# A change to a kernel

A Trainium2 kernel in raw Bass. Each change is traced through the code before it is run; then its result is given, and at the end why.

## The inputs

The reference program's inputs, by name, type and shape:

~~~text
x: float32 [16, 128, 256]
ctx_2048: float32 [16, 128, 256]
mask_BxS2_bf1: bool [16, 128]
mask_Bx1xSxS2_ff0: float32 [16, 1, 128, 128]
mask_BxS2_ik0: int32 [16, 128]
L0_xattn_ln1_w: float32 [256]
L0_xattn_ln1_b: float32 [256]
L0_xattn_q_w: float32 [256, 256]
L0_xattn_q_b: float32 [256]
L0_xattn_k_w: float32 [256, 256]
L0_xattn_k_b: float32 [256]
L0_xattn_v_w: float32 [256, 256]
L0_xattn_v_b: float32 [256]
L0_xattn_cproj_w: float32 [256, 256]
L0_xattn_cproj_b: float32 [256]
L0_xattn_ln2_w: float32 [256]
L0_xattn_ln2_b: float32 [256]
L0_xattn_fc_w: float32 [256, 1024]
L0_xattn_fc_b: float32 [1024]
L0_xattn_proj_w: float32 [1024, 256]
L0_xattn_proj_b: float32 [256]
L1_xattn_Wq: float32 [256, 256]
L1_xattn_bq: float32 [256]
L1_xattn_Wk: float32 [256, 64]
L1_xattn_bk: float32 [64]
L1_xattn_Wv: float32 [256, 64]
L1_xattn_bv: float32 [64]
L1_xattn_Wo: float32 [256, 256]
L1_xattn_bo: float32 [256]
L1_xattn_gamma: float32 [256]
L1_xattn_beta: float32 [256]
L2_xattn_q_w: float32 [256, 256]
L2_xattn_q_b: float32 [256]
L2_xattn_kv_w: float32 [256, 512]
L2_xattn_kv_b: float32 [512]
L2_xattn_out_w: float32 [256, 256]
L2_xattn_out_b: float32 [256]
L2_xattn_postnorm_w: float32 [256]
L2_xattn_mlp_w1: float32 [256, 1024]
L2_xattn_mlp_b1: float32 [1024]
L2_xattn_mlp_w2: float32 [1024, 256]
L2_xattn_mlp_b2: float32 [256]
L3_xattn_Wq: float32 [256, 256]
L3_xattn_Wk: float32 [256, 256]
L3_xattn_Wv: float32 [256, 256]
L3_xattn_Wo: float32 [256, 256]
L3_xattn_ln_gamma: float32 [256]
L3_xattn_ln_beta: float32 [256]
L3_xattn_gate: float32 [1]
~~~

## The kernel

This version passes the check below. Parts that the changes do not touch are left out, as marked.

~~~python
from contextlib import ExitStack
import numpy as np
import concourse.bass as bass
from concourse import mybir
B = 16
T = 128
D = 256
DT = D // 128
INNER = 4 * D
FT = INNER // 128
G = 2
GT = G * T
GROUPS = B // G
BIG = 3.0e38
LARGEST = float(np.finfo(np.float32).max)
PR = 96
ROWS = 97
# ... lines 18 to 20 left out
    def __init__(self, name, heads, head, kv_heads, key_tiles, unit, scale, eps, ln_x=False, ln_c=False,
                 load_ct=False, store_ct=False, mlp=False, float_mask=False):
        self.name, self.heads, self.head, self.kv_heads = name, heads, head, kv_heads
        self.key_tiles, self.unit, self.scale, self.eps = key_tiles, unit, scale, eps
        self.ln_x, self.ln_c, self.load_ct, self.store_ct = ln_x, ln_c, load_ct, store_ct
        self.mlp, self.float_mask = mlp, float_mask
        self.group = heads // kv_heads
        self.kc = kv_heads * head
        self.k_rows, self.k_tiles = min(self.kc, 128), -(-self.kc // 128)
        self.units = [(b, h) for b in range(G) for h in range(0, heads, unit)]
# ... lines 31 to 36 left out
LAYERS = [
# ... lines 38 to 42 left out
ITERS = GROUPS * len(LAYERS)
# ... lines 44 to 56 left out
def layer_of(i):
    return LAYERS[i // GROUPS]
# ... lines 59 to 119 left out
    total, done, at, low, placed = sum(c for _, c in work), 0.0, 0, {}, {}
# ... lines 121 to 127 left out
        at = min(max(at, want, low), places - 1)
# ... lines 129 to 132 left out
class Signal:
    def __init__(self, sem, step=1):
        self.sem, self.step, self.count, self.risen = sem, step, {}, set()
    def plan(self, keys):
        for key in keys:
            assert key not in self.count, key
            self.count[key] = len(self.count) + 1
    def rise(self, key):
        assert key in self.count and key not in self.risen, key
        self.risen.add(key)
        return self.sem, self.step
    def at(self, key):
        return self.step * self.count[key]
def xattn_program(nc, ins, out):
# ... lines 147 to 149 left out
    with ctx:
        def sb(name, shape, dt=F32):
            return ctx.enter_context(nc.sbuf_tensor(name, shape, dt))
# ... lines 153 to 155 left out
        def signal(name, step=1):
            signals.append(Signal(ctx.enter_context(nc.semaphore(name)), step))
            return signals[-1]
        def f32(ap):
            return ap.bitcast(F32)
        def repeat(ap, n):
            return ap.unsqueeze(1).broadcast_to([ap.shape[0], n, ap.shape[1]])
        def flat(ap):
            return ap.rearrange("p a b -> p (a b)")
        BIG_COLS, SMALL_COLS = 4 * DT * D + 2 * DT * INNER, 4 * DT * D
        w_big = [sb(f"w_big_{x}", [128, BIG_COLS], F32R) for x in ("hi", "lo")]
        w_small = [sb(f"w_small_{x}", [128, SMALL_COLS], F32R) for x in ("hi", "lo")]
        stacks = [sb(f"stacks{s}", [128, 48 * GT], BF16) for s in range(2)]
        VALUES = 2 * G * 16 * 17 + 24
        values = [sb(f"values{s}", [128, VALUES]) for s in range(2)]
        probs = sb("probs", [128, 4, 512])
# ... lines 172 to 180 stand in the diff
        x_hi, x_lo = (sb(f"x_{x}", [128, DT, GT], F32R) for x in ("hi", "lo"))
        c_hi, c_lo = (sb(f"c_{x}", [128, DT, GT], F32R) for x in ("hi", "lo"))
        p_hi, p_lo = (sb(f"p_{x}", [128, DT, GT], F32R) for x in ("hi", "lo"))
        hid_hi, hid_lo = (sb(f"hid_{x}", [128, FT, GT], F32R) for x in ("hi", "lo"))
        t32 = [sb(f"t32_{s}", [128, DT, GT]) for s in range(4)]
# ... lines 186 to 188 left out
        m_neg = sb("m_neg", [128, 2, 8])
        m_parts = sb("m_parts", [128, 2, 128], BF16)
        m_rows = sb("m_rows", [128, 2, 128], BF16)
        r_inv = sb("r_inv", [128, 2, 8])
        stats = {f: sb(f"stats_{f}", [128, G, 6]) for f in "xp"}
        moments = {f: sb(f"moments_{f}", [128, G, 2]) for f in "xp"}
        variance = {f: sb(f"variance_{f}", [128, G]) for f in "xp"}
        rstd = {f: sb(f"rstd_{f}", [128, G]) for f in "xp"}
        minus_half = sb("minus_half", [128, G])
# ... lines 198 to 204 stand in the diff
        rows.update({("L2", x): rows["L0", x] for x in ("v", "o", "m")})
        rows.update({("L1", x): sb(f"row_L1_{x}", [128, LAYERS[1].kc if x == "v" else D])
                     for x in ("v", "o", "gamma", "beta")})
        cols = {layer.name: sb(f"cols_{layer.name}", [128, 12 + FT]) for layer in LAYERS}
# ... lines 209 to 211 left out
        mask_f = heads_out[1][0:B, 0, 0:T]
# ... lines 213 to 215 left out
        ps_a = [ctx.enter_context(nc.psum_tensor(f"ps_a{i}", [128, 512], F32)) for i in range(2)]
        ps_b = [ctx.enter_context(nc.psum_tensor(f"ps_b{i}", [128, 512], F32)) for i in range(2)]
# ... lines 218 to 226 left out
        units = [(i, b, h0) for i in range(ITERS) for b, h0 in layer_of(i).units]
        N = len(units)
        first_unit = [units.index((i,) + layer_of(i).units[0]) for i in range(ITERS)]
        last_unit = [first_unit[i] + len(layer_of(i).units) - 1 for i in range(ITERS)]
        before = {i: [key for key, _ in side_work(i)] for i in (-2, -1)}
# ... lines 232 to 236 left out
        side = before[-2] + before[-1] + [key for n in range(N) for h in range(2) for key in beside[n, h]] + behind
        def in_psum(key):
            return key[0] in ("F", "V", "TX", "TC", "Q", "K", "TO", "M", "O", "TL") or key[0:2] == ("W", "L3")
        uses = [key for key in side if in_psum(key) and not (key[0] == "M" and key[2] == 1)]
        use_of = {key: n for n, key in enumerate(uses)}
# ... lines 242 to 250 stand in the diff
        halves = [(n, f) for n in range(N) for f in range(2)]
        chunk_keys = [key for key in side if key[0] == "W"]
        of_layer = {layer.name: [("W",) + c for c in CHUNKS[layer.name]] for layer in LAYERS}
# ... lines 254 to 263 left out
            return (i, layer.key_tiles - 1, len(K_SLOTS) - 1) if layer.float_mask else (i, "bias")
# ... lines 265 to 274 left out
        def att_bank(key):
            return ps_d[att_use_of[key] % 2]
# ... lines 277 to 283 stand in the diff
        tanh_ready.plan(["gate"])
        const_loaded = signal("const_loaded", 16)
        const_loaded.plan(["u8", "i32", "gate"])
        bias_stored = signal("bias_stored", 16)
        bias_stored.plan(["bias", "ok"])
# ... lines 289 to 310 left out
        y_stored = [signal(f"y_stored{s}", 16) for s in range(2)]
        spread_ready = {f: signal(f"spread_ready_{f}") for f in "xp"}
# ... lines 313 to 320 stand in the diff
        lo_ready = signal("lo_ready")
        p0_ready = signal("p0_ready")
# ... lines 323 to 326 left out
        gamma_done = signal("gamma_done")
        y_scaled = signal("y_scaled")
        a_full, a_out, m_ready = signal("a_full"), signal("a_out"), signal("m_ready")
        b_full, b_out = signal("b_full"), signal("b_out")
        mt_full, mt_out = signal("mt_full"), signal("mt_out")
        pv_full, pv_out = signal("pv_full"), signal("pv_out")
        ot_full, ot_out = signal("ot_full"), signal("ot_out")
        step_sem = ctx.enter_context(nc.semaphore("vector_step"))
        steps = {"n": 0}
        s_full.plan([key for key in side if in_psum(key) and not (key[0] == "M" and key[2] == 0)])
# ... lines 337 to 344 left out
        w_lo.plan([key for key in chunk_keys if not low_by_dve(key)])
        w_lo_dve.plan([key for key in chunk_keys if low_by_dve(key) and key[1] != "L3"])
# ... lines 347 to 351 left out
        for f in "xp":
            for g in (spread_ready, rstd_ready, norm_ready):
                g[f].plan(normed[f])
# ... lines 355 to 362 stand in the diff
        ct_stored.plan([(i, x) for i in range(ITERS) if layer_of(i).store_ct for x in ("hi", "lo")])
        residual_ready.plan([key[1] for key in side if key[0] == "RB"])
        mlp_bias_added.plan([key[1] for key in side if key[0] == "MB"])
        for i in range(ITERS):
# ... lines 367 to 370 left out
            for k in range(layer.key_tiles):
                k_written[s][k].plan([i])
                k_stacked[s].plan([(i, k, n) for n in range(len(K_SLOTS))])
            if not layer.float_mask:
                k_stacked[s].plan([(i, "bias")])
# ... lines 376 to 382 stand in the diff
            of = w_big if layer.mlp else w_small
            return [t[:, start:start + tiles * width].rearrange("p (k n) -> p k n", k=tiles) for t in of]
        def q_stack(i):
            layer = layer_of(i)
            return stacks[i % 2][:, 0:layer.heads * GT].rearrange("p (h t) -> p h t", t=GT)
        def k_stack(i):
            layer = layer_of(i)
            first, n = layer.heads, layer.key_tiles * layer.kv_heads
            return stacks[i % 2][:, first * GT:(first + n) * GT].rearrange("p (k h t) -> p k h t", k=layer.key_tiles,
                                                                           t=GT)
        def value_columns(i):
            layer = layer_of(i)
# ... lines 395 to 400 stand in the diff
            return values[i % 2][:, first:first + 32]
        def by_head(ap, layer):
# ... lines 403 to 422 left out
        def homes(key, part):
# ... lines 424 to 430 left out
            to = weight(matrix, layer)[part][:, tile, :]
# ... lines 432 to 434 left out
        def turned_homes(key, part):
# ... lines 436 to 438 left out
            for into in range(DT):
                of = d[:, 128 * into:128 * into + 128]
                if matrix in ("q", "k"):
                    n = 128 // layer.head
                    to = by_dimension(weight(matrix, layer)[part][:, into, :], layer.heads)
# ... lines 444 to 476 left out
        for layer in LAYERS:
# ... lines 478 to 480 left out
        with nc.Block() as block:
# ... lines 482 to 531 left out
                            sp.wait_ge(bias_stored.sem, bias_stored.at("ok"))
# ... lines 533 to 564 left out
                sp.wait_ge(const_ready.sem, const_ready.at("ok"))
# ... lines 566 to 599 left out
            def _(pe):
# ... lines 601 to 619 left out
                def transposed_projection(key, matrix, source, tiles, rows_n):
                    d = take(key)
                    hi, lo = weight(matrix, layer_of(key[1]))
                    for t in range(tiles):
                        cut = slice(rows_n * t, rows_n * t + rows_n)
# ... lines 625 to 628 left out
                def projection(key, matrix, source, width):
                    d = take(key)
                    hi, lo = weight(matrix, layer_of(key[1]))
                    for b in range(G):
                        cut = slice(b * T, b * T + T)
# ... lines 634 to 646 left out
                def side_step(key):
# ... lines 648 to 695 left out
                    elif kind == "F":
# ... lines 697 to 703 left out
                        for j in range(2):
                            cut = slice((2 * c + j) * 128, (2 * c + j) * 128 + 128)
# ... lines 706 to 709 left out
                    elif kind == "M":
# ... lines 711 to 716 left out
                        cut = slice(b * T, b * T + T)
# ... lines 718 to 729 left out
                def scores_for_maxima(n, f):
                    i, b, h0 = units[n]
                    layer, s, cut = layer_of(i), i % 2, slice(b * T, b * T + T)
                    U, KT = layer.unit, layer.key_tiles
# ... lines 734 to 741 stand in the diff
                        pe.wait_ge(a_out.sem, a_out.at((n - 1, f)))
                    for j in range(U // 2):
                        h = h0 + f * (U // 2) + j
# ... lines 745 to 748 left out
                    last.then_inc(*a_full.rise((n, f)))
                def turn_maxima(n):
                    pe.wait_ge(m_ready.sem, m_ready.at(n))
                    d = att_take(("MT", n))
                    nc.tensor.transpose(d[:, 0:64].bitcast(BF16), m_parts[:, n % 2, :], ident_b[:]).then_inc(
# ... lines 754 to 777 stand in the diff
                    layer, KT = layer_of(i), layer_of(i).key_tiles
                    if n == first_unit[i]:
# ... lines 780 to 783 left out
                    pe.wait_ge(b_out.sem, b_out.at((n, 1)))
# ... lines 785 to 793 left out
                    last.then_inc(*pv_full.rise(n))
                def turn_outputs(n):
                    pe.wait_ge(pv_out.sem, pv_out.at(n))
# ... lines 797 to 799 left out
                    last.then_inc(*ot_full.rise(n))
                pe.wait_ge(eye_ready.sem, eye_ready.at("eye"))
                for key in before[-2] + before[-1]:
                    side_step(key)
                for f in range(2):
# ... lines 805 to 811 stand in the diff
                            scores_for_maxima(n + 1, f)
# ... lines 813 to 819 stand in the diff
                        weighted_values(n - 1)
                    if n < N:
# ... lines 822 to 826 left out
            def _(act):
# ... lines 828 to 832 left out
                def evacuate(key, layer, w_col=None, b_col=None):
                    to = temp(key)
# ... lines 835 to 837 left out
                    if w_col is None:
                        nc.scalar.activation(flat(to[:]), d[:], ACT.Copy).then_inc(*left(key))
                        return
                    c = cols[layer.name]
                    for kt in range(DT):
                        last = nc.scalar.activation(
                            to[:, kt, :], d[:, kt * GT:kt * GT + GT], ACT.Identity,
                            scale=c[:, w_col + kt:w_col + kt + 1],
                            bias=c[:, b_col + kt:b_col + kt + 1] if b_col is not None else 0.0)
                    last.then_inc(*left(key))
                def side_step(key):
                    kind, i = key[0], key[1]
                    if kind == "W":
                        layer = LAYERS[int(key[1][1])]
                        scale = layer.scale if key[2] == "q" else 1.0
# ... lines 853 to 883 left out
                    elif kind in ("Q", "K"):
# ... lines 885 to 893 left out
                        for t in range(tiles):
                            last = nc.scalar.activation(
                                parts[n % 2][0:rows_n, 0, t, :], d[0:rows_n, t * GT:t * GT + GT], ACT.Identity,
                                bias=cols[layer.name][0:rows_n, col + t:col + t + 1] if layer.name != "L3" else 0.0)
# ... lines 898 to 902 left out
                    elif kind == "F":
# ... lines 904 to 908 left out
                        for j in range(2):
                            col = F_COL + 2 * c + j
                            last = nc.scalar.activation(temp(key)[:, j, :], d[:, j * GT:(j + 1) * GT],
                                                        ACT.Gelu_apprx_tanh,
                                                        bias=cols[layer_of(i).name][:, col:col + 1])
# ... lines 914 to 916 left out
                def load_x(i):
                    if i > 0:
                        act.wait_ge(s_full.sem, s_full.at(("TX", i - 1)))
                    if i >= GROUPS:
                        act.wait_ge(y_stored[i % 2].sem, y_stored[i % 2].at(i - GROUPS))
                    act.dma_start(x_in[:], tokens(x_dram[i // GROUPS], i)).then_inc(*x_loaded.rise(i))
                def load_c(i):
                    if i in c_loaded.count:
# ... lines 925 to 931 stand in the diff
                        g = i % GROUPS
                        act.wait_ge(s_full.sem, s_full.at(("V", i - 1, 0)))
                        act.wait_ge(ct_stored.sem, ct_stored.at((GROUPS - 1, "lo")))
                        for n, (x, t) in enumerate((("hi", c_hi), ("lo", c_lo))):
                            act.dma_start(f32(flat(t[:])), ct_dram[g, n, :, :]).then_inc(*ct_loaded.rise((i, x)))
                def load_mask(i):
# ... lines 938 to 944 stand in the diff
                            *mask_loaded[i % 2].rise(i))
                def load_residual(i):
# ... lines 947 to 950 left out
                    if i >= GROUPS:
                        act.wait_ge(y_stored[i % 2].sem, y_stored[i % 2].at(i - GROUPS))
                    act.dma_start(x_tok[i % 2][:], tokens(x_dram[i // GROUPS], i)).then_inc(
                        *residual_loaded[i % 2].rise(i))
                def load_columns(layer):
                    g = cols_loaded[layer.name]
# ... lines 957 to 962 stand in the diff
                act.wait_ge(eye_ready.sem, eye_ready.at("half"))
                nc.scalar.activation(act_spare[:, 1:2], minus_half[:, 0:1], ACT.Exp)
# ... lines 965 to 974 left out
                load_columns(LAYERS[3])
                act.wait_ge(*last_low(LAYERS[0], ("o",)))
                for n in range(N + 1):
                    if n == first_unit[11]:
# ... lines 979 to 993 stand in the diff
                                load_residual(units[n][0] - 1)
                            if real(units[n][0] + 1):
                                load_mask(units[n][0] + 1)
                    if n:
                        act.wait_ge(pv_full.sem, pv_full.at(n - 1))
# ... lines 999 to 1004 stand in the diff
                load_residual(ITERS - 1)
                for key in behind:
                    side_step(key)
            @block.vector
            def _(dve):
# ... lines 1010 to 1014 left out
                def tick():
                    steps["n"] += 1
                    return step_sem, 1
                def here():
                    dve.wait_ge(step_sem, steps["n"])
                def norm_stats(f, i, source, eps, square):
                    for b in range(G):
                        nc.vector.bn_stats(out=stats[f][:, b, :], in_=source[:, b, :]).then_inc(*tick())
                    here()
                    for b in range(G):
                        nc.vector.bn_aggr(out=moments[f][:, b, :], in_=stats[f][:, b, :]).then_inc(*tick())
                    here()
                    if square:
                        nc.vector.tensor_tensor(out=variance[f][:], in0=moments[f][:, :, 0], in1=moments[f][:, :, 0],
                                                op=ALU.mult).then_inc(*tick())
                        here()
                        nc.vector.scalar_tensor_tensor(
                            out=variance[f][:], in0=moments[f][:, :, 1], scalar=eps, in1=variance[f][:], op0=ALU.add,
                            op1=ALU.add).then_inc(*spread_ready[f].rise(i))
                    else:
                        nc.vector.tensor_scalar(variance[f][:], moments[f][:, :, 1], eps, None, ALU.add).then_inc(
# ... lines 1036 to 1050 left out
                def side_step(key):
                    kind, i = key[0], key[1]
                    if kind == "W" and key[1] == "L3":
                        scale = LAYERS[3].scale if key[2] == "q" else 1.0
# ... lines 1055 to 1061 left out
                    elif kind == "W" and low_by_dve(key):
                        dve.wait_ge(w_hi.sem, w_hi.at(key))
                        scale = LAYERS[int(key[1][1])].scale if key[2] == "q" else 1.0
# ... lines 1065 to 1087 left out
                    elif kind in ("Q", "K"):
# ... lines 1089 to 1095 left out
                        for t in range(tiles):
# ... lines 1097 to 1105 left out
                            if t < tiles - 1:
                                last.then_inc(*tick())
# ... lines 1108 to 1113 left out
                    elif kind == "V":
                        layer, k = layer_of(i), key[2]
                        if i >= 2 and k == 0:
                            dve.wait_ge(pv_full.sem, pv_full.at(last_unit[i - 2]))
                        to = value_columns(i)
                        if i % GROUPS < 2 and layer.name != "L3" and k == 0:
                            nc.vector.memset(to[:, :, :, layer.head:layer.head + 1], 1.0).then_inc(*tick())
# ... lines 1121 to 1123 left out
                        for b in range(G):
# ... lines 1125 to 1131 left out
                            if b < G - 1:
                                last.then_inc(*tick())
                        last.then_inc(*left(key))
                    elif kind == "MK":
                        s = i % 2
# ... lines 1137 to 1146 stand in the diff
                        if layer.name == "L3":
                            dve.wait_ge(residual_loaded[s].sem, residual_loaded[s].at(i))
                            d = full(key)
                            for b in range(G):
# ... lines 1151 to 1154 left out
                                if b < G - 1:
                                    last.then_inc(*tick())
# ... lines 1157 to 1161 left out
                        nc.vector.tensor_tensor(out=flat(h[:]), in0=d[:], in1=flat(h[:]), op=ALU.add).then_inc(*left(key))
# ... lines 1163 to 1173 left out
                    elif kind == "M" and key[2] == 1:
# ... lines 1175 to 1177 left out
                        nc.vector.tensor_tensor(out=flat(h[:]), in0=d[:], in1=flat(h[:]), op=ALU.add).then_inc(*left(key))
                def maxima(n):
                    i, b, h0 = units[n]
# ... lines 1181 to 1206 stand in the diff
                        nc.vector.tensor_reduce(
                            out=m_neg[:, p, f * (U // 2):(f + 1) * (U // 2)],
                            in_=ps_a[f][:].rearrange("p (h k) -> p h k", h=U // 2), axis=AX.X, op=ALU.max,
                            negate=True).then_inc(*a_out.rise((n, f)))
                    dve.wait_ge(a_out.sem, a_out.at((n, 1)))
                    nc.vector.tensor_copy(m_parts[:, p, 0:U], m_neg[:, p, 0:U]).then_inc(*tick())
                    here()
                    nc.vector.tensor_tensor(out=m_parts[:, p, 8:8 + U], in0=m_neg[:, p, 0:U], in1=m_parts[:, p, 0:U],
                                            op=ALU.subtract).then_inc(*m_ready.rise(n))
                def divide(n):
                    i, b, h0 = units[n]
                    layer = layer_of(i)
                    U, HD = layer.unit, layer.head
                    if n == first_unit[i] and i >= 2:
                        dve.wait_ge(s_full.sem, s_full.at(("TO", i - 2)))
                    if n == first_unit[i] and i == 1:
                        dve.wait_ge(bias_stored.sem, bias_stored.at("ok"))
                    dve.wait_ge(ot_full.sem, ot_full.at(n))
                    d = att_bank(("OT", n))[:, 0:U * 32].rearrange("p (h e) -> p h e", e=32)
                    nc.vector.reciprocal(r_inv[:, n % 2, 0:U].unsqueeze(2), d[:, :, HD:HD + 1]).then_inc(*tick())
                    here()
                    nc.vector.tensor_tensor(
                        out=by_head(heads_out[i % 2][:, b, h0 * HD:(h0 + U) * HD], layer), in0=d[:, :, 0:HD],
                        in1=r_inv[:, n % 2, 0:U].unsqueeze(2).broadcast_to([128, U, HD]), op=ALU.mult).then_inc(
                        *ot_out.rise(n))
                def clear_and_mask():
                    for s in range(2):
                        nc.vector.memset(values[s][:], 0.0).then_inc(*cleared.rise(f"v{s}"))
                    nc.vector.memset(m_parts[:], 0.0).then_inc(*cleared.rise("no_max"))
                    for s in range(2):
                        nc.vector.memset(f32(stacks[s][:, 32 * GT:48 * GT]), 0.0).then_inc(*cleared.rise(f"k{s}"))
                    for s in range(2):
# ... lines 1239 to 1245 stand in the diff
                        *const_ready.rise("select"))
                    dve.wait_ge(const_loaded.sem, const_loaded.at("gate"))
                    nc.vector.tensor_copy(mask_f, mask_u8).then_inc(*const_ready.rise("mask_f"))
                    dve.wait_ge(const_ready.sem, const_ready.at("mask_f"))
                    nc.vector.tensor_reduce(out=key_ok[:, 1:2], in_=mask_f, axis=AX.X, op=ALU.add).then_inc(
                        *const_ready.rise("count"))
                    nc.vector.tensor_scalar(mask_b[:, 0, :], mask_f, 0.0, -BIG, ALU.is_equal, ALU.mult).then_inc(
                        *const_ready.rise("bias0"))
                    nc.vector.tensor_scalar(mask_b[:, 1, :], mask_i32, 0.0, -BIG, ALU.is_equal, ALU.mult).then_inc(
                        *const_ready.rise("bias1"))
                    dve.wait_ge(const_ready.sem, const_ready.at("bias1"))
                    nc.vector.reciprocal(key_ok[:, 2:3], key_ok[:, 1:2]).then_inc(*const_ready.rise("inverse"))
                    dve.wait_ge(const_ready.sem, const_ready.at("inverse"))
                    nc.vector.tensor_scalar(key_ok[:, 0:1], key_ok[:, 2:3], 0.0, 1.0, ALU.mult, ALU.add).then_inc(
                        *const_ready.rise("ok"))
                def scale_query_bias(layer):
                    dve.wait_ge(*all_columns(layer))
                    q = cols[layer.name][:, Q_COL:Q_COL + DT]
                    nc.vector.tensor_scalar(q, q, layer.scale, None, ALU.mult).then_inc(
                        *vectors_ready.rise(layer.name))
                def later_vectors():
                    scale_query_bias(LAYERS[1])
                    dve.wait_ge(factor_loaded.sem, factor_loaded.at("ok"))
                    dve.wait_ge(tanh_ready.sem, tanh_ready.at("gate"))
                    nc.vector.tensor_scalar(gate[:, 2:2 + B], gate[:, 2:2 + B], gate[:, 1:2], None,
                                            ALU.mult).then_inc(*const_ready.rise("factors"))
# ... lines 1272 to 1278 left out
                    side_step(key)
                maxima(0)
                for n in range(N + 2):
                    if n == first_unit[1]:
                        later_vectors()
                    if n == first_unit[12]:
                        scale_query_bias(LAYERS[2])
                    if n + 1 < N:
                        maxima(n + 1)
                    for h in range(2):
# ... lines 1289 to 1295 left out
            def _(pool):
# ... lines 1297 to 1300 left out
                def low_half(key, hi, lo):
                    pool.wait_ge(hi_ready.sem, hi_ready.at(key))
                    nc.gpsimd.tensor_tensor(out=lo, in0=temp(key)[:], in1=f32(hi), op=ALU.subtract).then_inc(
                        *lo_ready.rise(key))
                def side_step(key):
# ... lines 1306 to 1320 left out
                    elif kind == "F":
                        cut = slice(2 * key[2], 2 * key[2] + 2)
                        low_half(key, hid_hi[:, cut, :], hid_lo[:, cut, :])
                    elif kind in ("Q", "K"):
                        layer, n = layer_of(i), projected.index(key)
                        rows_n, tiles = (128, DT) if kind == "Q" else (layer.k_rows, layer.k_tiles)
                        pool.wait_ge(p1_ready.sem, p1_ready.at(key))
                        nc.gpsimd.tensor_tensor(out=parts[n % 2][0:rows_n, 2, 0:tiles, :],
# ... lines 1329 to 1339 stand in the diff
                            pool.wait_ge(*all_columns(layer))
                        to = x_tok[s]
                        if layer.name == "L2":
                            to = norm
# ... lines 1344 to 1348 left out
                        nc.gpsimd.tensor_tensor(out=to[:], in0=x_tok[s][:], in1=repeat(rows[layer.name, "o"][:], G),
                                                op=ALU.add).then_inc(*residual_ready.rise(i))
                    elif kind == "O" and layer_of(i).name != "L3":
                        power("p", i)
                    elif kind == "NP" and layer_of(i).float_mask:
                        pool.wait_ge(norm_ready["p"].sem, norm_ready["p"].at(i))
                        nc.gpsimd.tensor_tensor(out=norm[:], in0=norm[:], in1=repeat(rows["L1", "gamma"][:], G),
                                                op=ALU.mult).then_inc(*gamma_done.rise(i))
                        pool.wait_ge(gamma_done.sem, gamma_done.at(i))
                        nc.gpsimd.tensor_tensor(out=norm[:], in0=norm[:], in1=repeat(rows["L1", "beta"][:], G),
                                                op=ALU.add).then_inc(*y_scaled.rise(i))
                    elif kind == "MB":
                        s = i % 2
                        pool.wait_ge(norm_ready["p"].sem, norm_ready["p"].at(i))
# ... lines 1363 to 1368 stand in the diff
                nc.gpsimd.affine_select(out=ident[:], in_=ident[:], compare_op=ALU.not_equal, fill=1.0, base=0,
                                        pattern=[[-1, 128]], channel_multiplier=1).then_inc(*eye_ready.rise("eye"))
# ... lines 1371 to 1377 stand in the diff
                    side_step(key)
def kernel(**inputs):
# ... lines 1380 to 1395 left out
~~~

## The check

Each version is built for the chip and then run in the instruction-level simulator with its race detector on. The run must end, and the outputs must be finite and agree with the reference within bounds. A version can fail by a data race, a semaphore race, a deadlock, NaN or inf, wrong values, a read of memory that it has not written, or a refusal by the build. The simulator fills memory that was never written with NaN and refuses most reads of bytes that still belong to an earlier tile.

## Change 1, to the kernel above

~~~diff
--- before.py
+++ after.py
@@ -172,9 +172,7 @@
         x_in = sb("x_in", [128, G, D])
         c_tok = sb("c_tok", [128, G, D])
         mask_tok = [sb(f"mask_tok{s}", [128, G, T]) for s in range(2)]
-        MASK_COL = DT * (2 * D + 2 * LAYERS[1].kc)
-        mask_hi, mask_lo = ([t[:, MASK_COL + s * GT:MASK_COL + (s + 1) * GT].rearrange("p (b k) -> p b k", b=G)
-                             for s in range(2)] for t in w_small)
+        z_odd = sb("z_odd", [128, 512])
         x_tok = [sb(f"x_tok{s}", [128, G, D]) for s in range(2)]
         norm = sb("norm", [128, G, D])
         heads_out = [sb(f"heads_out{s}", [128, G, D]) for s in range(2)]
@@ -198,7 +196,6 @@
         spare = sb("spare", [128, 1])
         act_spare = sb("act_spare", [128, 2])
         ident = sb("ident", [128, 128])
-        ident_r = sb("ident_r", [128, 128], F32R)
         ident_b = sb("ident_b", [128, 128], BF16)
         select = sb("select", [128, 8, 128], BF16)
         rows = {("L0", x): sb(f"row_{x}", [128, D]) for x in ("v", "o", "m")}
@@ -242,9 +239,11 @@
         projected = [key for key in side if key[0] in ("Q", "K")]
         temps = [key for key in side if key[0] in ("TX", "TC", "TO", "TL", "F", "Q", "K")]
         temp_of = {key: n for n, key in enumerate(temps)}
+        def is_masked(n):
+            return 0 <= n < N and layer_of(units[n][0]).float_mask
         att_uses = []
         for n in range(N + 2):
-            att_uses += [("MT", n)] if n < N else []
+            att_uses += [("MT", n)] if n < N and not is_masked(n) else []
             att_uses += [("OT", n - 2)] if n >= 2 else []
             att_uses += [("PV", n - 1)] if 1 <= n <= N else []
         att_use_of = {key: n for n, key in enumerate(att_uses)}
@@ -277,7 +276,7 @@
         eye_ready = signal("eye_ready")
         eye_ready.plan(["zero", "half", "eye"])
         const_ready = signal("const_ready")
-        const_ready.plan(["eye_b", "eye_r", "select", "mask_f", "count", "bias0", "bias1", "inverse", "ok", "factors"])
+        const_ready.plan(["eye_b", "select", "mask_f", "count", "bias0", "bias1", "inverse", "ok", "factors"])
         cleared = signal("cleared")
         cleared.plan(["no_max", "v0", "v1", "k0", "k1", "one0", "one1"])
         tanh_ready = signal("tanh_ready")
@@ -313,8 +312,8 @@
         rstd_ready = {f: signal(f"rstd_ready_{f}") for f in "xp"}
         norm_ready = {f: signal(f"norm_ready_{f}") for f in "xp"}
         mask_clamped = signal("mask_clamped")
-        mask_hi_ready = signal("mask_hi_ready")
-        mask_lo_ready = signal("mask_lo_ready")
+        z_less = [signal(f"z_less{f}") for f in range(2)]
+        bias_cleared = signal("bias_cleared")
         s_full = signal("s_full")
         s_out = [signal(f"s_out{i}") for i in range(2)]
         hi_ready = signal("hi_ready")
@@ -355,8 +354,11 @@
         masked = [i for i in range(ITERS) if layer_of(i).float_mask]
         for i in masked:
             mask_loaded[i % 2].plan([i])
-        for g in (mask_clamped, mask_hi_ready, mask_lo_ready, gamma_done, y_scaled):
+        for g in (mask_clamped, gamma_done, y_scaled):
             g.plan(masked)
+        for g in z_less:
+            g.plan([n for n in range(N) if is_masked(n)])
+        bias_cleared.plan(range(2))
         x_loaded.plan(range(ITERS))
         c_loaded.plan([i for i in range(ITERS) if not layer_of(i).load_ct])
         ct_loaded.plan([(i, x) for i in range(ITERS) if layer_of(i).load_ct for x in ("hi", "lo")])
@@ -376,7 +378,9 @@
             y_stored[s].plan([i])
         for g in (a_full, a_out, b_full, b_out):
             g.plan(halves)
-        for g in (m_ready, mt_full, mt_out, pv_full, pv_out, ot_full, ot_out):
+        for g in (m_ready, mt_full, mt_out):
+            g.plan([n for n in range(N) if not is_masked(n)])
+        for g in (pv_full, pv_out, ot_full, ot_out):
             g.plan(range(N))
         def weight(key, layer):
             start, tiles, width = layer.place[key]
@@ -395,6 +399,10 @@
             n = G * layer.key_tiles
             return values[i % 2][:, 0:n * layer.kv_heads * (layer.head + 1)].rearrange(
                 "p (g h e) -> p g h e", g=n, e=layer.head + 1)
+        def z_half(n, f):
+            if n % 2:
+                return z_odd[:] if f else flat(c_tok[:])
+            return f32(stacks[units[n][0] % 2][:, (40 + 4 * f) * GT:(44 + 4 * f) * GT])
         def stationary_values(i, block, h):
             layer = layer_of(i)
             first = (block * layer.kv_heads + h) * (layer.head + 1)
@@ -734,8 +742,8 @@
                     if n == first_unit[i] and f == 0:
                         pe.wait_ge(q_stacked[s].sem, q_stacked[s].at((i, 2)))
                         pe.wait_ge(k_stacked[s].sem, k_stacked[s].at(last_key_load(i)))
-                        if layer.float_mask:
-                            pe.wait_ge(mask_lo_ready.sem, mask_lo_ready.at(i))
+                        if i - GROUPS in masked and i < 2 * GROUPS + 2:
+                            pe.wait_ge(bias_cleared.sem, bias_cleared.at(s))
                         if i < 2:
                             pe.wait_ge(cleared.sem, cleared.at("one1"))
                     if n >= 1:
@@ -754,24 +762,27 @@
                         *mt_full.rise(n))
                 def scores_less_maxima(n):
                     i, b, h0 = units[n]
-                    layer, s, cut = layer_of(i), i % 2, slice(b * T, b * T + T)
+                    layer, cut = layer_of(i), slice(b * T, b * T + T)
                     pe.wait_ge(mt_out.sem, mt_out.at(n))
                     for f in range(2):
                         if n >= 1:
                             pe.wait_ge(b_out.sem, b_out.at((n - 1, f)))
                         d = ps_b[f]
-                        if layer.float_mask:
-                            for j, m in enumerate((mask_hi[s], mask_lo[s])):
-                                nc.tensor.matmul(d[:], m[:, b, :], repeat(ident_r[:], 4), start=j == 0, stop=False,
-                                                 skip_group_check=True)
                         for j in range(4):
                             u, k = (j, f) if layer.key_tiles == 2 else (4 * f + j, 0)
                             to = d[:, j * T:(j + 1) * T]
                             nc.tensor.matmul(to, k_stack(i)[0:ROWS, k, (h0 + u) // layer.group, cut],
-                                             q_stack(i)[0:ROWS, h0 + u, cut], start=not layer.float_mask, stop=False,
-                                             skip_group_check=layer.float_mask)
-                            last = nc.tensor.matmul(to, select[:, u, :], m_rows[:, n % 2, :], start=False, stop=True,
-                                                    skip_group_check=layer.float_mask)
+                                             q_stack(i)[0:ROWS, h0 + u, cut], start=True, stop=False)
+                            last = nc.tensor.matmul(to, select[:, u, :], m_rows[:, n % 2, :], start=False, stop=True)
+                        last.then_inc(*b_full.rise((n, f)))
+                def turn_scores(n):
+                    for f in range(2):
+                        if n >= 1:
+                            pe.wait_ge(b_out.sem, b_out.at((n - 1, f)))
+                        pe.wait_ge(z_less[f].sem, z_less[f].at(n))
+                        for j in range(4):
+                            last = nc.tensor.transpose(ps_b[f][:, j * T:(j + 1) * T],
+                                                       z_half(n, f)[:, j * T:(j + 1) * T], ident[:])
                         last.then_inc(*b_full.rise((n, f)))
                 def weighted_values(n):
                     i, b, h0 = units[n]
@@ -805,7 +816,7 @@
                     scores_for_maxima(0, f)
                 pe.wait_ge(const_ready.sem, const_ready.at("select"))
                 for n in range(N + 2):
-                    if n < N:
+                    if n < N and not is_masked(n):
                         turn_maxima(n)
                     if n + 1 < N:
                         for f in range(2):
@@ -813,7 +824,10 @@
                     if n < N:
                         for key in beside[n, 0]:
                             side_step(key)
-                        scores_less_maxima(n)
+                        if is_masked(n):
+                            turn_scores(n)
+                        else:
+                            scores_less_maxima(n)
                     if n >= 2:
                         turn_outputs(n - 2)
                     if 1 <= n <= N:
@@ -925,7 +939,7 @@
                         if i - 1 in c_loaded.count:
                             act.wait_ge(s_full.sem, s_full.at(("TC", i - 1)))
                         elif i:
-                            act.wait_ge(a_out.sem, a_out.at((last_unit[masked[-1]], 1)))
+                            act.wait_ge(b_full.sem, b_full.at((last_unit[masked[-1]], 0)))
                         act.dma_start(c_tok[:], tokens(ins["ctx_2048"], i)).then_inc(*c_loaded.rise(i))
                 def load_ct(i):
                     if layer_of(i).load_ct:
@@ -938,7 +952,6 @@
                     if layer_of(i).float_mask:
                         if i - 2 in masked:
                             act.wait_ge(a_out.sem, a_out.at((last_unit[i - 2], 1)))
-                            act.wait_ge(mask_lo_ready.sem, mask_lo_ready.at(i - 2))
                         g = i % GROUPS
                         act.dma_start(mask_tok[i % 2][:], ins["mask_Bx1xSxS2_ff0"].rearrange("b o q k -> b (o q) k")[
                             g * G:g * G + G, :, :].rearrange("b q k -> q b k")).then_inc(
@@ -957,6 +970,12 @@
                     for n, (to, of) in enumerate(column_loads(layer)):
                         with nc.allow_non_contiguous_dma(reason="a few hundred elements, once in a layer"):
                             act.dma_start(to, of).then_inc(*g.rise(n))
+                def maxima_less_scores(n):
+                    act.wait_ge(a_out.sem, a_out.at((n, 1)))
+                    for j in range(4):
+                        z = z_half(n, 1)[:, j * T:(j + 1) * T]
+                        last = nc.scalar.activation(z, z, ACT.Identity, scale=-1.0, bias=m_neg[:, n % 2, 4 + j:5 + j])
+                    last.then_inc(*z_less[1].rise(n))
                 load_columns(LAYERS[0])
                 act.wait_ge(const_loaded.sem, const_loaded.at("gate"))
                 nc.scalar.activation(gate[:, 1:2], gate[:, 0:1], ACT.Tanh).then_inc(*tanh_ready.rise("gate"))
@@ -979,15 +998,17 @@
                         act.wait_ge(v_bias_stored.sem, v_bias_stored.at("v"))
                         act.wait_ge(mlp_bias_added.sem, mlp_bias_added.at(GROUPS - 1))
                         load_columns(LAYERS[2])
-                    if n < N:
+                    if n < N and not is_masked(n):
                         act.wait_ge(mt_full.sem, mt_full.at(n))
                         nc.scalar.activation(m_rows[:, n % 2, :], att_bank(("MT", n))[:, 0:64].bitcast(BF16),
                                              ACT.Copy).then_inc(*mt_out.rise(n))
+                    if n < N:
                         for key in beside[n, 0]:
                             side_step(key)
                         for f in range(2):
                             act.wait_ge(b_full.sem, b_full.at((n, f)))
-                            nc.scalar.activation(probs[:, (2 * n + f) % 4, :], ps_b[f][:], ACT.Exp).then_inc(
+                            nc.scalar.activation(probs[:, (2 * n + f) % 4, :], ps_b[f][:], ACT.Exp,
+                                                 scale=-1.0 if is_masked(n) and f else 1.0).then_inc(
                                 *b_out.rise((n, f)))
                         if n == first_unit[units[n][0]]:
                             if real(units[n][0] - 1):
@@ -999,6 +1020,8 @@
                         width = layer_of(units[n - 1][0]).unit * 32
                         nc.scalar.activation(o_t[:, (n - 1) % 2, 0:width], att_bank(("PV", n - 1))[:, 0:width],
                                              ACT.Copy).then_inc(*pv_out.rise(n - 1))
+                    if is_masked(n + 1):
+                        maxima_less_scores(n + 1)
                     if n < N:
                         for key in beside[n, 1]:
                             side_step(key)
@@ -1137,10 +1160,6 @@
                         dve.wait_ge(mask_loaded[s].sem, mask_loaded[s].at(i))
                         nc.vector.tensor_scalar(mask_tok[s][:], mask_tok[s][:], -BIG, None, ALU.max).then_inc(
                             *mask_clamped.rise(i))
-                        if i - 2 in masked:
-                            dve.wait_ge(b_full.sem, b_full.at((last_unit[i - 2], 1)))
-                        dve.wait_ge(mask_clamped.sem, mask_clamped.at(i))
-                        nc.vector.tensor_copy(mask_hi[s][:], mask_tok[s][:]).then_inc(*mask_hi_ready.rise(i))
                     elif kind == "O":
                         layer, s = layer_of(i), i % 2
                         h = x_tok[s]
@@ -1181,26 +1200,22 @@
                     layer = layer_of(i)
                     U, p = layer.unit, n % 2
                     if layer.float_mask:
-                        dve.wait_ge(a_full.sem, a_full.at((n, 1)))
-                        nc.vector.tensor_copy(spare[:], minus_half[:, 0:1])
-                        junk = c_tok[:].rearrange("p a b -> p (a b)").bitcast(BF16)
-                        for u in range(U):
-                            last = nc.vector.tensor_tensor_reduce(
-                                out=junk[:, u * T:(u + 1) * T], in0=ps_a[u // 4][:, u % 4 * T:(u % 4 + 1) * T],
-                                in1=mask_tok[i % 2][:, b, :], scale=1.0, scalar=-LARGEST, op0=ALU.add, op1=ALU.max,
-                                accum_out=m_neg[:, p, u:u + 1])
-                            if u == U // 2 - 1:
-                                last.then_inc(*a_out.rise((n, 0)))
-                            elif u < U - 1:
-                                last.then_inc(*tick())
-                        last.then_inc(*a_out.rise((n, 1)))
-                        dve.wait_ge(a_out.sem, a_out.at((n, 1)))
-                        nc.vector.tensor_scalar(m_parts[:, p, 0:U], m_neg[:, p, 0:U], -1.0, None, ALU.mult).then_inc(
-                            *tick())
-                        here()
-                        nc.vector.scalar_tensor_tensor(
-                            out=m_parts[:, p, 8:8 + U], in0=m_neg[:, p, 0:U], scalar=-1.0, in1=m_parts[:, p, 0:U],
-                            op0=ALU.mult, op1=ALU.subtract).then_inc(*m_ready.rise(n))
+                        if n == first_unit[i]:
+                            dve.wait_ge(mask_clamped.sem, mask_clamped.at(i))
+                        if is_masked(n - 2):
+                            dve.wait_ge(b_full.sem, b_full.at((n - 2, 1)))
+                        for f in range(2):
+                            dve.wait_ge(a_full.sem, a_full.at((n, f)))
+                            nc.vector.tensor_copy(spare[:], minus_half[:, 0:1])
+                            for j in range(4):
+                                u = 4 * f + j
+                                last = nc.vector.tensor_tensor_reduce(
+                                    out=z_half(n, f)[:, j * T:(j + 1) * T], in0=ps_a[f][:, j * T:(j + 1) * T],
+                                    in1=mask_tok[i % 2][:, b, :], scale=1.0, scalar=-LARGEST, op0=ALU.add,
+                                    op1=ALU.max, accum_out=m_neg[:, p, u:u + 1])
+                                if j < 3:
+                                    last.then_inc(*tick())
+                            last.then_inc(*a_out.rise((n, f)))
                         return
                     for f in range(2):
                         dve.wait_ge(a_full.sem, a_full.at((n, f)))
@@ -1239,7 +1254,6 @@
                         nc.vector.memset(stacks[s][PR:PR + 1, 0:16 * GT], 1.0).then_inc(*cleared.rise(f"one{s}"))
                     dve.wait_ge(eye_ready.sem, eye_ready.at("eye"))
                     nc.vector.tensor_copy(ident_b[:], ident[:]).then_inc(*const_ready.rise("eye_b"))
-                    nc.vector.tensor_copy(ident_r[:], ident[:]).then_inc(*const_ready.rise("eye_r"))
                     nc.vector.tensor_tensor(
                         out=select[:], in0=ident[:, 0:8].unsqueeze(2).broadcast_to([128, 8, 128]),
                         in1=ident[:, 8:16].unsqueeze(2).broadcast_to([128, 8, 128]), op=ALU.add).then_inc(
@@ -1329,11 +1343,6 @@
                                                 in0=temp(key)[0:rows_n, 0:tiles, :],
                                                 in1=parts[n % 2][0:rows_n, 1, 0:tiles, :],
                                                 op=ALU.subtract).then_inc(*parts_ready.rise(key))
-                    elif kind == "MK":
-                        s = i % 2
-                        pool.wait_ge(mask_hi_ready.sem, mask_hi_ready.at(i))
-                        nc.gpsimd.tensor_tensor(out=mask_lo[s][:], in0=mask_tok[s][:], in1=f32(mask_hi[s][:]),
-                                                op=ALU.subtract).then_inc(*mask_lo_ready.rise(i))
                     elif kind == "RB":
                         layer, s = layer_of(i), i % 2
                         if i % GROUPS == 0:
@@ -1363,6 +1372,11 @@
                         nc.gpsimd.tensor_tensor(out=x_tok[s][:], in0=x_tok[s][:],
                                                 in1=repeat(rows[layer_of(i).name, "m"][:], G), op=ALU.add).then_inc(
                             *mlp_bias_added.rise(i))
+                def scores_less_maxima(n):
+                    pool.wait_ge(a_out.sem, a_out.at((n, 0)))
+                    z = z_half(n, 0).rearrange("p (h k) -> p h k", h=4)
+                    nc.gpsimd.tensor_tensor(out=z, in0=z, in1=m_neg[:, n % 2, 0:4].unsqueeze(2).broadcast_to(
+                        [128, 4, T]), op=ALU.subtract).then_inc(*z_less[0].rise(n))
                 nc.gpsimd.memset(ident[:], 0.0).then_inc(*eye_ready.rise("zero"))
                 nc.gpsimd.memset(minus_half[:], -0.5).then_inc(*eye_ready.rise("half"))
                 pool.wait_ge(eye_ready.sem, eye_ready.at("half"))
@@ -1371,7 +1385,14 @@
                 for key in before[-2] + before[-1]:
                     side_step(key)
                 for n in range(N):
+                    for s in range(2):
+                        if n == first_unit[2 * GROUPS - 1 + s]:
+                            pool.wait_ge(b_full.sem, b_full.at((n - 1, 1)))
+                            nc.gpsimd.memset(stacks[s][PR:PR + 1, 40 * GT:48 * GT], 0.0).then_inc(
+                                *bias_cleared.rise(s))
                     for h in range(2):
+                        if h == 0 and is_masked(n + 1):
+                            scores_less_maxima(n + 1)
                         for key in beside[n, h]:
                             side_step(key)
                 for key in behind:
~~~

### Trace

1. Hunks in order.
- 172: mask_hi/mask_lo views of w_small go; z_odd [128,512] fp32 arrives.
- 198: ident_r goes.
- 242: is_masked; MT leaves att_uses for masked units.
- 277, 313, 355, 376: "eye_r" and two mask signals go; z_less[0..1] and bias_cleared arrive; m_ready, mt_full, mt_out skip masked units.
- 395: z_half names stacks columns 40 to 48 (even n), c_tok and z_odd (odd n).
- 734, 754, 805, 813: PE waits bias_cleared; turn_scores transposes z into ps_b.
- 925, 938: the c_tok load waits b_full; the mask load drops one wait.
- 957, 979, 999: ACT forms m - z, and Exp gets scale -1.
- 1137, 1181, 1239: DVE drops mask_hi, writes z and drops ident_r.
- 1329, 1363, 1371: Pool drops mask_lo, forms z - m and clears row 96.

2. Space and shapes. z_odd adds 2048 bytes per partition and ident_r returns 512, so growth is 1536. Hidden allocations prevent an exact total. A z half in stacks is 4*256 = 1024 bf16, which is 512 fp32; c_tok flattened is 2*256 = 512. Each transpose is [128,128] fp32 against fp32 `ident`, and four fill 2 KiB, one bank. All z operands touched by Pool are in SBUF. The Trainium skill's PSUM page bars Pool from PSUM, and Pool touches none here.

3. Arithmetic. DVE writes z = score + mask and m = max into m_neg, not negated. Pool: z - m, Exp scale 1. ACT: `scale=-1.0, bias=m_neg[...4 + j...]` gives m - z, and Exp with -1 restores z - m. Pool covers heads 0 to 3 and ACT heads 4 to 7, matching f = 0 and 1. With masks clamped to -3e38, a fully masked row gives z near m, finite. The transpose turns [query, key] into [key, query], the old orientation of ps_b. The precision of ps_a depends on matmul lines left out; it waits for all q and k stack loads.

4. Does z overwrite live keys? Masked i are 8 to 15. The old MASK_COL region and the 40-column start suit L1 stacks below column 40; L1's head counts are left out. For the first masked unit, i = 8 uses stacks[0], last read for i = 6. DVE waits `a_full.at((n, f))`, and PE issued those scores after all its reads of that stack for i = 6; the tensor page states that matmuls complete in program order. i = 9 against i = 7 closes likewise.

5. Reuse of z. maxima(n) waits `b_full.at((n - 2, 1))` when n-2 is masked. That increment follows turn_scores(n-2), which waited both z_less signals. So z and m_neg[:, n%2] are free of Pool, ACT and PE readers. At the first unmasked unit after L1 this wait is absent from the DVE path. Can m_neg be overwritten early? Its a_full(n) comes from PE trip n-1, after turn_scores(n-2) in trip n-2, so z_less(n-2) is already met. Closed.

6. Back to L2. Columns 40 to 48, row 96, held zero and now hold z. Pool at n = first_unit[15] waits b_full(last_unit[14],1) and clears stacks[0]; at first_unit[16] it waits b_full(last_unit[15],1) and clears stacks[1]. PE tests `i - GROUPS in masked and i < 2 * GROUPS + 2`, so i = 16 waits value 1 and i = 17 waits value 2. Scores of i = 16 are issued on PE trip last_unit[15], while clear 0 needs only last_unit[14]: no cycle. Clear 1 needs b_full(last_unit[15],1), which needs clear 0 only. Rows 0 to 95 come from the key loads. Their wait and the bias columns are in omitted lines, so nothing printed shows an overlap.

7. c_tok. Unit counts per iteration are even because G = 2, so last_unit[15] is odd and its f = 0 half is c_tok. The load waits exactly `b_full.at((last_unit[masked[-1]], 0))`. Could this wait deadlock? It would if i = 16 loaded c_tok, since PE issues scores of i = 16 before that b_full. L1 cannot load c_tok, because the earlier junk writes used it. The next layer to load it is set in omitted lines; if that is i = 24, the wait is long met. The old wait on a_out(last_unit[15],1) already left almost no room for TC(16) and K(16) ahead of the i = 16 scores, which makes i = 24 the plausible reading. Not proven.

8. Cross-engine order for masked n+1, trip n. PE scores need a_out(n); DVE maxima(n+1) raises a_out(n+1,0) and (n+1,1). Pool subtracts at h = 0; ACT after Exp(n) and the PV copy. PE reads z on trip n+1. Nothing in trip n waits z_less(n+1). The first masked unit is served in the trip before it, since both calls test n + 1. At n = N, is_masked(N + 1) is false.

9. att banks. In masked runs the uses alternate OT, PV, so two back is OT(n-3) for OT(n-2) and PV(n-2) for PV(n-1); both evacuations occur a trip earlier. Leaving the run: OT(n-3), PV(n-2), MT(n), OT(n-2), PV(n-1). MT(n) needs divide(n-3), in DVE trip n-1; PV(n-1) needs mt_out(n), met before PE passes scores_less_maxima(n). Closed. No m_ready, mt_full or mt_out wait remains for masked n, as turn_maxima, PE's scores_less_maxima and the ACT copy are guarded.

10. Mask. load_mask(i) waits a_out(last_unit[i-2],1), the last reader of mask_tok now that Pool's is gone. MK clamps it, and maxima at first_unit[i] waits mask_clamped. Pool's MK key now matches no printed branch, which does nothing.

11. spare. `tensor_copy(spare[:], minus_half[:, 0:1])` now runs twice per unit, with no self wait between. Is this a write race? Both writes are DVE's, carry the same value, are never read in the printed lines, and four reductions lie between. The vector page says that a following op does not start until the pipe empties, unless it is not held; its warning concerns a read after a write. DVE reads no z or m_neg in this path. How the detector treats two such writes is not shown, so some risk remains.

12. ps_b. turn_scores waits b_out(n-1,f) before writing each bank, and ACT waits b_full(n,f) before reading. Each 128-column transpose overwrites its own columns, and nothing accumulates on them. The next unmasked unit begins with start=True. Closed.

13. Weighing. No printed line leads to a certain failure. The riskiest new access is z written into stacks and c_tok, closed by `b_full.at((n - 2, 1))`, bias_cleared and the c_tok load's b_full wait. Residual risks are the omitted layer table behind step 7, the precision of ps_a, SBUF space and the spare writes. The forecast is a pass.

Verdict before the run: it passes the check (chance of passing: 70 in 100).

### Result

The version failed with a data race.

~~~text
RaceCondition: Single-core race (core 0)
WRITE(spare) without proper synchronization with prior op WRITE(spare) which is DVE instruction #459, but this WRITE is only synchronized with DVE instructions through #458.
Prior Instruction I-16997 : DVE TensorCopy wait:S[a_full]>=65 out=[dt.float32@spare_set:[[1, 128], [1, 1]]] in=[dt.float32@minus_half_set:[[2, 128], [1, 1]]] 
Current Instruction I-17003 : DVE TensorCopy wait:S[a_full]>=66 out=[dt.float32@spare_set:[[1, 128], [1, 1]]] in=[dt.float32@minus_half_set:[[2, 128], [1, 1]]] 
~~~

## Trying a fix

Step 11 named this fault and let it stand. `a_full` 65 and 66 are the f = 0 and f = 1 waits of unit 32; their `TensorCopy` instructions both write `spare`. #459 is the first copy, and DVE has waited only through #458. A wait on DVE's latest tick closes it.

~~~diff
--- before.py
+++ after.py
@@ -1206,4 +1206,5 @@
                             dve.wait_ge(b_full.sem, b_full.at((n - 2, 1)))
                         for f in range(2):
+                            here()
                             dve.wait_ge(a_full.sem, a_full.at((n, f)))
                             nc.vector.tensor_copy(spare[:], minus_half[:, 0:1])
~~~

At f = 1, `here()` waits for the tick of the third f = 0 reduction, behind the first copy. At the next unit it waits for a tick at least as late as the third f = 1 reduction, so that pair is closed too. Only earlier DVE ticks are awaited, so no cycle, tick or byte is added. The first race stopped the run at the first masked unit; layout, the later handover of c_tok and stacks, and numerical error remain unproved. Chance of passing: 77 in 100.

The patched version failed with a data race.

~~~text
RaceCondition: Serialization hazard (Pool instruction with Q7 core 6 writing SBUF partitions 96-111 then Pool instruction with Q7 core 0 writing SBUF partitions 96-111): the earlier instruction is Pool instruction #265 and engine Pool is only synchronized with Pool instructions through #264 when the current instruction issues; two Q7 cores both reading, or both writing, the same 16 SBUF partitions at the same time can corrupt data and hang the Pool engine (seen on trn2 hardware). Make the Pool engine wait for the earlier instruction's completion before it issues the current one.
Earlier instruction:
I-21089 :  PL TensorTensor wait:S[gamma_done]>=6 out=[dt.float32@norm_set:[[512, 128], [1, 512]]] in=[dt.float32@norm_set:[[512, 128], [1, 512]], dt.float32@row_L1_beta_set:[[256, 128], [0, 2], [1, 256]]] op=AluOpType.add  update:S[y_scaled]++1
Current instruction:
[cut]
~~~

### A second try, on top of the first

The `spare` race is gone; a fault it hid now shows. Pool #265 is the beta add of `norm`, after `gamma_done` 6, that is i = 13; its core 6 writes partitions 96-111, and Pool has waited only through #264. The current instruction is cut. Core 0 reaches partition 96 only from an operand that starts there, and the one such Pool write printed is the change's memset of `stacks[s][PR:PR + 1, ...]`, so it is very likely that one, at first_unit[15]. Its `b_full` wait leaves Pool's later side work open, here the beta add, and the next subtraction may overlap the memset. A repair must part core 0 from its neighbours on both sides. Clearing row 96 on DVE does so without new Pool waits.

~~~diff
--- before.py
+++ after.py
@@ -1295,4 +1295,9 @@
                 maxima(0)
                 for n in range(N + 2):
+                    for s in range(2):
+                        if n == first_unit[2 * GROUPS - 1 + s]:
+                            dve.wait_ge(b_full.sem, b_full.at((n - 1, 1)))
+                            nc.vector.memset(stacks[s][PR:PR + 1, 40 * GT:48 * GT], 0.0).then_inc(
+                                *bias_cleared.rise(s))
                     if n == first_unit[1]:
                         later_vectors()
@@ -1387,9 +1392,4 @@
                     side_step(key)
                 for n in range(N):
-                    for s in range(2):
-                        if n == first_unit[2 * GROUPS - 1 + s]:
-                            pool.wait_ge(b_full.sem, b_full.at((n - 1, 1)))
-                            nc.gpsimd.memset(stacks[s][PR:PR + 1, 40 * GT:48 * GT], 0.0).then_inc(
-                                *bias_cleared.rise(s))
                     for h in range(2):
                         if h == 0 and is_masked(n + 1):
~~~

DVE has no Q7 cores, and `b_full` orders the memset after all writers and readers of z in that stack. DVE trip n - 1 already waited for `a_full` of unit n, and PE raises `b_full` of n - 1 after that without needing DVE's trip n, so no cycle arises. Clear 0 still precedes the scores of i = 16, clear 1 those of i = 17. The left-out bias loads and the c_tok reload remain the open risks. Chance of passing: 80 in 100.

The patched version passed the check.

The run confirms that no race on `spare` is left and that clearing row 96 on DVE ends the Pool hazard; the patched version was not run on a chip. It removes both faults that the messages report and keeps the change; for `spare` it only satisfies the detector. The second message's current instruction was cut, so naming the memset was an inference; the pass bears it out, since the second try takes only that memset and its wait from Pool. `here()` adds order beyond the copies, since DVE also waits for earlier reductions. In two trips DVE holds `maxima(n + 1)` until `b_full` of unit n - 1. Whether `here()` is needed at f = 0 was not tested alone.

## Why change 1 failed

The rule for `spare`, from the message, is that on DVE same-engine order alone does not order two writes. Before the change each unit made one copy and then waited on its own `a_out.at((n, 1))`. The new wait on `a_full.at((n, 1))` is a PE signal that does not depend on the unit's first copy.

The second rule, also from a message, is that between two Pool instructions in which different Q7 cores both read, or both write, the same 16 partitions, Pool needs a wait that covers the earlier one's completion, or an explicit drain. Cores are counted from the operand's start partition. In its printed lines the kernel before the change cleared row 96 of `stacks` only on DVE, which has no such cores.

On a chip (not run) both copies store the same -0.5 value and no printed line reads `spare`, so for that pair only the checker objects. The vector page's stale-data warning concerns reads after writes. The Pool hazard is real on trn2.

The trace in hindsight. Step 11 reached the exact pair and left it open: "Both writes are DVE's, carry the same value, are never read in the printed lines, and four reductions lie between." None of those supplies a wait. Its appeal to the emptying pipe gave a reason about the chip, not about the detector. Tracing what `a_full.at((n, 1))` implies about DVE would have settled it, since PE waits there only for `a_out.at((n - 1, 1))`. Step 13 then ranked this unordered pair as a residual risk.

Step 6 followed the clearing of row 96 through `b_full` and `bias_cleared`, but compared it only with z, the scores and the key loads. It did not ask which Q7 core serves an operand that starts at partition 96, or which Pool instructions stand next to it in the queue. `b_full` does not cover Pool's beta add, which stands just before the memset in Pool's queue. The patched version moves the memset to DVE, where the question does not arise.

To carry over. When an unsignalled scratch write moves into a loop, find the wait that covers its previous execution on the same engine. Equal values, no reader or instructions in between do not make two writes ordered for the race detector. For a Pool instruction that starts above partition 0, also ask which core serves its partitions, and what Pool wait separates it from Pool instructions before and after it in which another core reads, or writes, the same 16 partitions as it does.
